# A change to a kernel

A Trainium2 kernel in raw Bass. Each change is traced through the code before it is run; then its result is given, and at the end why.

## The inputs

From the reference program:

~~~python
kernel_name = 'mk_gnn_resnorm_d2_gnn_r8_31c97c'
~~~

The reference program's inputs, by name, type and shape:

~~~text
x: float32 [12500, 64]
src: int32 [400000]
dst: int32 [400000]
edge_attr_64: float32 [400000, 64]
L0_gnn_u: float32 [16, 64]
L0_gnn_W1: float32 [128, 64]
L0_gnn_b1: float32 [64]
L0_gnn_g1: float32 [64]
L0_gnn_be1: float32 [64]
L0_gnn_W2: float32 [128, 64]
L0_gnn_b2: float32 [64]
L0_gnn_g2: float32 [64]
L0_gnn_be2: float32 [64]
L1_gnn_W: float32 [64, 64]
L1_gnn_b: float32 [64]
L1_gnn_eps: float32 []
~~~

## The kernel

This version passes the check below. Parts that the changes do not touch are left out, as marked.

~~~python
import concourse.bass as bass
from concourse import mybir
from contextlib import ExitStack
class Chain:
    def __init__(self, engine, sem, base=0):
        self.engine, self.sem, self.base, self.n = engine, sem, base, 0
    def link(self, instruction):
        self.n += 1
        instruction.then_inc(self.sem, 1)
        self.engine.wait_ge(self.sem, self.base + self.n)
def reuse(engine, sem, n):
    if not (isinstance(n, int) and n == 0):
        engine.wait_ge(sem, n)
def at(k, each, offset):
    return k * each + offset
def wait_at(engine, sem, k, each, offset):
    if not isinstance(k, int) or k * each + offset > 0:
        engine.wait_ge(sem, k * each + offset)
# ... lines 19 to 25 left out
def gnn_kernel(nc, x, src, dst, edge, W1, b1, g1, be1, W2, b2, g2, be2, W3, b3, eps1, out):
# ... lines 27 to 31 left out
    AX = mybir.AxisListType.X
    ds = bass.ds
    P = 128
    NODES, D = x.shape
    EDGES = edge.shape[0]
    EPS = 1e-5
    TG = 5
    EG = TG * P
    S = 5
    G = EDGES // EG
    SB = G // S
    WIN = 48
    NW = -(-NODES // WIN)
    HC = TG * D
    NP = 125
    NT = NODES // NP
    CT = 4
    CN = CT * NP
    PT = S * CT
    PIECES = NT // PT
    CHUNKS = NT // CT
    TABLE_POOL = 3 * NODES // 4
    BODY = 4 * S
    BODIES = G // BODY
# ... lines 56 to 58 left out
    src_v = src.rearrange("(sb n) -> sb n", sb=SB)
    dst_v = dst.rearrange("(sb n) -> sb n", sb=SB)
    first_v = dst.rearrange("(o g n) -> o g n", o=1, n=EG)[:, :, 0]
    x_v = x.rearrange("(p t) c -> p t c", p=NP)
    out_v = out.rearrange("(p t) c -> p (t c)", p=NP)
    h_dram = nc.dram_tensor("h_scratch", (G, D, EG), fp32, kind="Internal").ap()
    x1_dram = nc.dram_tensor("x1_scratch", (NODES, D), fp32, kind="Internal").ap()
# ... lines 66 to 68 left out
    x1_v = x1_dram.rearrange("(p t) c -> p (t c)", p=NP)
    def col(v):
        return v.rearrange("(a b) -> a b", b=1)
    ctx = ExitStack()
    with ctx:
        def sb(where, name, shape, dt=fp32):
            return where.enter_context(nc.sbuf_tensor(name, shape, dt))
        in_use = []
        def sem(name):
            in_use.append(nc.alloc_semaphore(name))
            return in_use[-1]
# ... lines 80 to 85 left out
        steps = ctx.enter_context(nc.semaphore("steps"))
        def carry_wait(engine):
            engine.sem_inc(steps, 1)
        gathered_x = [ctx.enter_context(nc.semaphore(f"gathered_x{s}")) for s in range(2 * S)]
        gathered_x1 = [ctx.enter_context(nc.semaphore(f"gathered_x1{s}")) for s in range(2 * S)]
        gathered_general = ctx.enter_context(nc.semaphore("gathered_general"))
        table = sb(ctx, "table", [P, NODES + WIN])
        x_nodes = sb(ctx, "x_nodes", [NP, NT * D])
        src_idx = sb(ctx, "src_idx", [P, (SB + 1) * S * TG], int32)
        rel5 = sb(ctx, "rel5", [P, G, TG])
        base_all = sb(ctx, "base_all", [P, G])
        base_row = sb(ctx, "base_row", [1, SB, 8], int32)
        idx_ring = sb(ctx, "idx_ring", [P, S, TG], int32)
        ident = sb(ctx, "ident", [P, P])
        halves = sb(ctx, "halves", [P, P])
        window = sb(ctx, "window", [P, WIN])
# ... lines 102 to 108 stand in the diff
        b2c = sb(ctx, "b2c", [D, 1])
        g2c = sb(ctx, "g2c", [D, 1])
        be2c = sb(ctx, "be2c", [D, 1])
        b3row = sb(ctx, "b3row", [NP, D])
        eps1c = sb(ctx, "eps1c", [P, 1])
        eps_c = sb(ctx, "eps_c", [P, 1])
        scale_col = sb(ctx, "scale_col", [P, 1])
        shift_col = sb(ctx, "shift_col", [P, 1])
# ... lines 117 to 119 left out
        PS = ctx.enter_context(nc.psum_tensor("PS", [P, 8, 512], fp32))
# ... lines 121 to 124 left out
        table_t = table[:, 0:NODES].rearrange("f (p t) -> f t p", t=NT)
# ... lines 126 to 133 left out
        def all_bodies(engine, body):
            body(0, BODY)
            with engine.Fori(1, BODIES) as k:
                body(k, BODY)
            body(BODIES, G - BODIES * BODY)
# ... lines 139 to 146 left out
        def turn_chunk(pe, c, turned):
            for u in range(2):
                last = nc.tensor.transpose(PS[:, c % S, u * NP:(u + 1) * NP],
                                           x_nodes[:, (4 * c + 2 * u) * D:(4 * c + 2 * u + 2) * D],
                                           ident[0:NP, 0:NP])
            last.then_inc(turned, 1)
        def index_tiles(rows):
            return rows[:, :].bitcast(fp32).rearrange("sb (q p j) -> sb q j p", q=S, j=TG)
        def turn_indices(pe, n, q, tiles, put):
            for j in range(TG):
                to = banks(2 * (n % 2), 2, P, TG * P)[:, j * P:j * P + SB]
                last = nc.tensor.transpose(to, tiles[:, q, j, :], ident[0:SB, 0:SB])
            last.then_inc(put, 1)
# ... lines 160 to 163 left out
        s_x = sem("s_x")
        s_w = sem("s_w")
# ... lines 166 to 171 stand in the diff
            base_f = sb(here, "base_f", [1, G])
            ones_row = sb(here, "ones_row", [1, P])
            ones_col = sb(here, "ones_col", [P, 1])
            W3_sb = sb(here, "W3_sb", [D, 2, D])
            with ExitStack() as prep:
                src_rows = sb(prep, "src_rows", [SB, S * EG], int32)
                iota_i = sb(prep, "iota_i", [P, WIN], int32)
                s_src = sem("s_src")
# ... lines 180 to 184 left out
                pieces_put = sem("pieces_put")
                pieces_taken = sem("pieces_taken")
# ... lines 187 to 196 stand in the diff
                                       (b1c[0:D, :], col(b1)), (b1c[D:P, :], col(b1)),
                                       (g1c[0:D, :], col(g1)), (g1c[D:P, :], col(g1)),
                                       (be1c[0:D, :], col(be1)), (be1c[D:P, :], col(be1)),
                                       (W2_sb[:, :], W2), (b2c[:, :], col(b2)), (g2c[:, :], col(g2)),
                                       (be2c[:, :], col(be2)), (b3row[:, :], b3.partition_broadcast(NP)),
                                       (eps_c[:, :], eps1.partition_broadcast(P))):
                            act.dma_start(to, of).then_inc(s_w, 16)
                    @block.gpsimd
                    def _(pool):
# ... lines 206 to 220 left out
                    def _(pe):
                        pe.wait_ge(s_ident, 1)
                        for q in range(S):
                            pe.wait_ge(src_float, q + 1)
                            if q >= 2:
                                pe.wait_ge(pieces_taken, q - 1)
                            turn_indices(pe, q, q, index_tiles(src_rows), pieces_put)
# ... lines 228 to 234 stand in the diff
                        dve.wait_ge(s_const, 1)
                        for q in range(S):
                            dve.wait_ge(pieces_put, q + 1)
                            take_indices(q, q, src_idx[:, 0:G * TG]).then_inc(pieces_taken, 1)
                        dve.wait_ge(pieces_taken, S)
                        nc.vector.tensor_copy(idx_flat, src_idx[:, 0:S * TG])
# ... lines 241 to 243 left out
            flag_f = sb(here, "flag_f", [1, 1])
            RING = 2 * S
# ... lines 246 to 253 stand in the diff
            ones_bf = sb(here, "ones_bf", [P, D], bf16)
            hot = sb(here, "hot_a", [P, 5, 2, TG, WIN], bf16)
# ... lines 256 to 270 left out
            zt_taken = sem("zt_taken")
            dense_done = sem("dense_done")
# ... lines 273 to 278 stand in the diff
            var_put = sem("var_put")
            var_sb = sem("var_sb")
# ... lines 281 to 286 left out
            with nc.Block() as block:
                @block.sync
                def _(sp):
                    def body(k, slots):
# ... lines 291 to 298 stand in the diff
                        r = g % RING
                        if g >= RING:
                            pool.wait_ge(rows_done, g + 1 - RING)
                            carry_wait(pool)
# ... lines 303 to 308 left out
                    pool.wait_ge(count_added, G)
                    pool.dma_start(counts_dram.rearrange("(o n) -> o n", o=1), table[D:D + 1, 0:NODES]).then_inc(counts_out, 16)
                    pool.wait_ge(counts_out, 16)
                @block.tensor
                def _(pe):
# ... lines 314 to 319 left out
                    for c in range(0, G, 512):
                        n = min(512, G - c)
                        last = nc.tensor.matmul(PS[:, 4 + c // 512, 0:n], ones_row[:, :],
                                                base_f[0:1, c:c + n], start=True, stop=True)
                    last.then_inc(base_put, 1)
# ... lines 325 to 331 left out
                    def turn_rows(k, s):
                        r = s % RING
                        wait_at(pe, zt_taken, k, BODY, s - 1)
                        pe.wait_ge(e_loaded[r], at(k, 32, 16 * (s // RING) + 16))
                        pe.wait_ge(gathered[r], at(k, 32 * TG, 16 * TG * (s // RING) + 16 * TG))
                        for j in range(TG):
                            last = nc.tensor.transpose(banks(2 * (s % 2), 2, P, EG)[:, j * P:(j + 1) * P],
                                                       Z[:, r, j, :], ident[:, :])
                        last.then_inc(rows_done, 1)
                    def dense(k, s, alone):
                        q, ab = s // 2, s % 2
                        bank = 4 + 2 * (q % 2)
                        pe.wait_ge(zt_taken, at(k, BODY, s + 1))
# ... lines 345 to 352 left out
                        pe.wait_ge(hot_ready, at(k, BODY, s + 1))
                        for j in range(TG):
                            last = nc.tensor.matmul(PS[0:D, bank + ab, HC:HC + WIN], ones_bf[:, :],
                                                    hot[:, q % 5, ab, j, :], start=(j == 0), stop=(j == TG - 1))
                        last.then_inc(dense_done, 1)
                    def body(k, slots):
                        for s in range(slots):
# ... lines 360 to 366 stand in the diff
                            pe.wait_ge(xT_odd, c + 1 - S)
                        turn_chunk(pe, c, x_turned)
# ... lines 369 to 371 left out
                    all_bodies(pe, body)
                    pe.wait_ge(count_added, G)
                    pe.wait_ge(h_ready, PAIRS + 1)
                    pe.wait_ge(mean_in, 1)
# ... lines 376 to 381 left out
                def _(act):
                    def store(k, q):
                        act.wait_ge(h_ready, at(k, 10, q + 1))
                        act.dma_start(h_dram[ds(at(k, BODY, 2 * q), 2)].rearrange("g f c -> (g f) c"),
                                      h_ring[:, q % 5, :]).then_inc(h_stored[q % 5], 16)
                    def body(k, slots):
                        for s in range(slots):
                            act.wait_ge(rows_done, at(k, BODY, s + 1))
                            wait_at(act, dense_done, k, BODY, s - 1)
                            act.activation(ZT[:, s % 2, :], banks(2 * (s % 2), 2, P, EG), ACT.Copy).then_inc(zt_taken, 1)
                            if s % 2 == 1 and not (isinstance(k, int) and k == 0 and s == 1):
                                store(k, s // 2 - 1)
                    for c in range(CHUNKS):
                        act.wait_ge(x_turned, c + 1)
                        act.activation(turned_to(c, 0), turned_put(c, 0), ACT.Copy).then_inc(xT_even, 1)
                    all_bodies(act, body)
                    store(BODIES, 1)
                    act.wait_ge(h_ready, PAIRS + 1)
                    act.dma_start(h_dram[G - 1], h_ring[0:D, 2, :]).then_inc(h_stored[2], 16)
# ... lines 401 to 403 left out
                        act.wait_ge(h_stored[q], 16 * len(range(q, PAIRS + 1, 5)))
                @block.vector
# ... lines 406 to 412 stand in the diff
                    nc.vector.tensor_copy(base_f[:, :], base_in[:, :]).then_inc(first_float, 1)
                    for q in range(S):
# ... lines 415 to 418 left out
                    chain.link(nc.vector.tensor_copy(base_all[:, :], banks(4, 2, P, G)))
                    chain.link(nc.vector.tensor_tensor(
# ... lines 421 to 423 left out
                    nc.vector.reduce_max(most[:, :], rel_flat, AX)
                    chain.link(nc.vector.tensor_reduce(least[:, :], rel_flat, AX, ALU.min))
                    chain.link(nc.vector.tensor_scalar(most[:, :], most[:, :], float(WIN - 1), None, ALU.is_gt))
                    chain.link(nc.vector.tensor_scalar(least[:, :], least[:, :], 0.0, None, ALU.is_lt))
                    nc.vector.tensor_tensor(bad[:, :], most[:, :], least[:, :], ALU.add).then_inc(bad_ready, 1)
                    for c in (0, D):
                        last = nc.vector.tensor_tensor(halves[:, c:c + D], ident[:, 0:D], ident[:, D:P], ALU.add)
# ... lines 431 to 437 stand in the diff
                    dve.wait_ge(s_w, 16 * WEIGHTS)
                    def one_hot(k, s):
                        wait_at(dve, dense_done, k, BODY, s + 1 - 10)
                        nc.vector.tensor_tensor(
                            hot[:, s // 2 % 5, s % 2, :, :], window[:, :].unsqueeze(1).to_broadcast([P, TG, WIN]),
                            rel5[:, ds(at(k, BODY, s), 1), :].rearrange("p g t -> p (g t)").unsqueeze(2)
                            .to_broadcast([P, TG, WIN]), ALU.is_equal).then_inc(hot_ready, 1)
                    def count(k, s, firsts):
                        wait_at(dve, count_added, k, BODY, s)
                        nc.vector.tensor_tensor(table[D:P, ds(firsts[s % S], WIN)], table[D:P, ds(firsts[s % S], WIN)],
                                                PS[0:D, 4 + s % 4, HC:HC + WIN], ALU.add).then_inc(count_added, 1)
                    def pair(k, q, firsts):
# ... lines 450 to 456 stand in the diff
                        wait_at(dve, h_stored[q % 5], k, 32, 16 * (q // 5))
# ... lines 458 to 463 stand in the diff
                            for t in range(-(-2 * q // S), (2 * q + 1) // S + 1):
                                firsts[t] = load_pair_windows(dve, at(k, 4, t), t % 2)
                            one_hot(k, 2 * q + 2)
                            pair(k, q, firsts)
                            if 2 * q + 3 < slots or slots == BODY:
                                one_hot(k, 2 * q + 3)
                        if slots < BODY:
# ... lines 471 to 482 stand in the diff
                    one_hot(0, 0)
# ... lines 484 to 491 stand in the diff
                    chain.link(nc.vector.tensor_tensor(off[:, :], off[:, :], off[:, :], ALU.mult))
                    nc.vector.tensor_tensor(var[:, :], moments[:, 1:2], off[:, :], ALU.add).then_inc(var_in, 1)
# ... lines 494 to 496 left out
                    chain.link(nc.vector.reciprocal(scale_col[:, :], var[:, :]))
                    chain.link(nc.vector.tensor_tensor(scale_col[:, :], scale_col[:, :], g1c[:, :], ALU.mult))
                    chain.link(nc.vector.tensor_tensor(mean[:, :], mean[:, :], b1c[:, :], ALU.add))
# ... lines 500 to 509 left out
        def pass_b(here):
# ... lines 511 to 528 left out
            DVE_TILES = 2
            BEHIND = 2
            def turned_rows(q, by_act):
                bank, tiles = 2 * (q % 2) + by_act, TG - DVE_TILES if by_act else DVE_TILES
                return PS[:, bank, 0:tiles * P].rearrange("p (j a c) -> p j a c", j=tiles, a=2)
            with nc.Block() as block:
                @block.sync
                def _(sp):
                    def body(k, slots):
                        for q in range(slots // 2):
                            wait_at(sp, silu_done, k, 10, q + 1 - 5)
                            sp.dma_start(hT[:, q % 5, :], h_dram[ds(at(k, BODY, 2 * q), 2)].rearrange("g f c -> (g f) c")
                                         ).then_inc(h_loaded[q % 5], 16)
                    all_bodies(sp, body)
                    sp.wait_ge(silu_done, PAIRS + 1 - 5)
                    sp.dma_start(hT[0:D, 2, :], h_dram[G - 1]).then_inc(h_loaded[2], 16)
                @block.scalar
                def _(act):
# ... lines 547 to 556 left out
                    def body(k, slots):
                        for q in range(slots // 2):
                            silu(k, q + 1, D if slots < BODY and q + 1 == slots // 2 else P)
                            take(k, q, 2)
                        if slots < BODY:
                            take(k, slots // 2, 1)
# ... lines 563 to 565 left out
                def _(pe):
                    def turn_rows(k, q, parts):
# ... lines 568 to 570 left out
                        for j in range(TG):
                            by_act = int(j >= DVE_TILES)
                            n = j - by_act * DVE_TILES
                            last = nc.tensor.transpose(PS[:, 2 * (q % 2) + by_act, n * P:n * P + parts],
                                                       mT[0:parts, q % 5, j * P:(j + 1) * P], ident[0:parts, 0:parts])
                        last.then_inc(turned, 1)
                    def segment_sum(k, q, slots):
                        for j in range(TG):
                            last = nc.tensor.matmul(
# ... lines 580 to 583 left out
                    def body(k, slots):
# ... lines 585 to 600 left out
                def _(dve):
# ... lines 602 to 653 left out
                def _(pool):
                    nc.gpsimd.memset(table[D:P, :], 0.0).then_inc(sums_cleared, 1)
                    pool.dma_start(counts[:, :], counts_dram.rearrange("(p t) -> p t", p=NP)).then_inc(counts_in, 16)
                    pool.wait_ge(shares_made, 1)
                    pool.dma_start(shares_dram.rearrange("(p t) -> p t", p=NP), counts[:, :]).then_inc(shares_out, 16)
                    pool.wait_ge(shares_out, 16)
                    load_shares(pool, 0, 2, shares, shares_in)
                    pool.wait_ge(shares_in, 32)
# ... lines 662 to 671 left out
        with ExitStack() as here:
# ... lines 673 to 695 left out
            with nc.Block() as block:
# ... lines 697 to 717 left out
                def _(act):
                    with act.If(act.value_load(flag[0:1, 0:1], min_val=0, max_val=1) > 0):
                        act.sem_inc(silu_done, 1)
                        with act.Fori(0, G) as g:
                            act.wait_ge(h_in, g * 16 + 16)
                            act.wait_ge(turned, g + 1)
                            act.activation(silu_slot[:, :], h_slot[:, :], ACT.Silu, bias=shift_col[0:D, :],
                                           scale=scale_col[0:D, :]).then_inc(silu_done, 1)
                @block.tensor
                def _(pe):
                    with pe.If(pe.value_load(flag[0:1, 0:1], min_val=0, max_val=1) > 0):
# ... lines 729 to 731 left out
                        with pe.Fori(0, G) as g:
# ... lines 733 to 735 left out
                            for j in range(TG):
                                last = nc.tensor.transpose(PS[:, 2, j * D:(j + 1) * D],
# ... lines 738 to 741 left out
                            with pe.Fori(0, NW) as w:
                                pe.wait_ge(hot_ready, g * NW + w + 1)
                                pe.wait_ge(added, g * NW + w + 1)
                                for j in range(TG):
                                    last = nc.tensor.matmul(PS[:, 1, 0:WIN], msg[:, j, :], hot[:, j, :],
# ... lines 747 to 749 left out
                def _(dve):
# ... lines 751 to 785 left out
        def piece(i):
            return x3[:, i * PT:(i + 1) * PT, :]
        def halves_of(put, i):
            return put[0:NP, 3 * (i % 2):3 * (i % 2) + 3, :].rearrange("p b c -> p (b c)")[:, 0:PT * D].rearrange(
                "p (t c) -> p t c", c=D)
        def centre(dve, i, chain, other, mean, z_ready, centered):
# ... lines 792 to 796 left out
            nc.vector.tensor_tensor(z, z, mean[:, :].unsqueeze(2).to_broadcast(wide_z),
                                    ALU.subtract).then_inc(centered, 1)
            dve.wait_ge(centered, i + 1)
        def moment(dve, i, square, var, squared, var_ready):
            dve.wait_ge(squared, i + 1)
            nc.vector.reduce_sum(var[:, i * PT:(i + 1) * PT], square[:, i % 2, :, :], AX).then_inc(var_ready, 1)
        def squares(act, i, square, centered, squared, var_ready):
# ... lines 804 to 806 left out
            act.activation(square[:, i % 2, :, :], piece(i), ACT.Square).then_inc(squared, 1)
        def shares_of(var, i):
            return var[:, i * PT:(i + 1) * PT].unsqueeze(2).to_broadcast(wide_z)
        clear_semaphores()
        with ExitStack() as here:
            later_shares = sb(here, "later_shares", [P, 2, QUARTER])
            stats = sb(here, "stats_n", [D, CHUNKS * 6])
            moments = sb(here, "moments_n", [D, 2])
# ... lines 815 to 818 left out
            var_z = sb(here, "var_z_n", [NP, NT])
# ... lines 820 to 841 left out
            x1_stored = sem("x1_stored")
            POOL_PIECES = 2
            with nc.Block() as block:
                @block.sync
                def _(sp):
                    for i in range(PIECES):
                        if i < POOL_PIECES:
# ... lines 849 to 857 stand in the diff
                        load_shares(pool, n, n + 1, later_shares[:, n - 2:n - 1, :], shares_in[n - 2])
                    sums = table[D:P, 2 * QUARTER:3 * QUARTER]
                    pool.wait_ge(shares_in[0], 16)
                    nc.gpsimd.tensor_tensor(sums, sums, later_shares[D:P, 0, :], ALU.mult).then_inc(last_mean_done, 1)
                    pool.wait_ge(h2_put, CHUNKS)
                    nc.gpsimd.memset(table[D:P, :], 0.0).then_inc(sums_cleared, 1)
                    pool.wait_ge(sums_cleared, 1)
                    for i in range(POOL_PIECES):
# ... lines 866 to 868 left out
                        nc.gpsimd.tensor_tensor(piece(i), piece(i), shares_of(var_z, i),
                                                ALU.mult).then_inc(x1_by_pool, 1)
                @block.tensor
                def _(pe):
                    pe.wait_ge(means_done, 3)
                    pe.wait_ge(last_mean_done, 1)
                    def turn(i):
# ... lines 876 to 883 stand in the diff
                        turn(i)
                    pe.wait_ge(h2_ready, CHUNKS)
                    for i in range(PIECES):
                        if i >= 2:
                            pe.wait_ge(n_z_ready, i - 1)
                        for s in range(S):
                            pe.wait_ge(act_ready[s], i + 1)
                            for t in range(CT):
                                last = nc.tensor.transpose(halves_of(PS, i)[:, s * CT + t, :],
                                                           act_ring[:, s, t * NP:(t + 1) * NP], ident[0:D, 0:D])
                            last.then_inc(act_turned[s], 1)
                @block.scalar
                def _(act):
                    def turn(i):
# ... lines 898 to 905 stand in the diff
                        turn(i)
                    act.wait_ge(var2_in, 1)
                    act.activation(root[:, :], moments[:, 1:2], ACT.Sqrt, bias=epsP[0:D, :]).then_inc(root2, 1)
                    act.wait_ge(bn2_ready, 1)
                    def silu(i):
                        for s in range(S):
                            reuse(act, act_turned[s], i)
                            carry_wait(act)
# ... lines 914 to 916 left out
                    def deviation(first, end):
                        act.wait_ge(n_var_ready, end)
                        act.activation(var_z[:, first * PT:end * PT], var_z[:, first * PT:end * PT], ACT.Sqrt,
                                       bias=epsP[0:NP, :], scale=1.0 / D).then_inc(n_root_done, 1)
# ... lines 921 to 929 left out
                def _(dve):
                    nc.vector.tensor_scalar(eps1c[:, :], eps_c[:, :], 1.0, None, ALU.add)
                    for n in (0, 1, 3):
                        sums = table[D:P, n * QUARTER:(n + 1) * QUARTER]
                        if n == 3:
                            dve.wait_ge(shares_in[1], 16)
                        nc.vector.tensor_tensor(sums, sums, (later_shares[D:P, 1, :] if n == 3 else shares[D:P, n, :]),
                                                ALU.mult).then_inc(means_done, 1)
                    def turn(i):
# ... lines 939 to 945 stand in the diff
                        turn(i)
                    dve.wait_ge(h2_stats, CHUNKS)
                    nc.vector.bn_aggr(moments[:, :], stats[:, :]).then_inc(var2_in, 1)
                    dve.wait_ge(root2, 1)
                    chain = Chain(dve, n_chain)
                    chain.link(nc.vector.reciprocal(root[:, :], root[:, :]))
                    chain.link(nc.vector.tensor_tensor(scale2[:, :], root[:, :], g2c[:, :], ALU.mult))
                    chain.link(nc.vector.tensor_tensor(root[:, :], moments[:, 0:1], scale2[:, :], ALU.mult))
                    nc.vector.tensor_tensor(shift2[:, :], be2c[:, :], root[:, :], ALU.subtract).then_inc(bn2_ready, 1)
# ... lines 955 to 958 left out
                    def x1_piece(i):
                        nc.vector.tensor_tensor(piece(i), piece(i), shares_of(var_z, i), ALU.mult).then_inc(x1_by_dve, 1)
# ... lines 961 to 966 left out
                    dve.sem_inc(n_shares, POOL_PIECES)
# ... lines 968 to 976 left out
        with ExitStack() as here:
            RING = 2 * S
            E = sb(here, "E", [P, RING, TG, D])
            X = sb(here, "X", [P, RING, TG, D])
            AHEAD = 3
            SUMS = 4
# ... lines 983 to 994 left out
            with nc.Block() as block:
                @block.sync
                def _(sp):
                    def load(k, s):
                        wait_at(sp, sum_put, k, BODY, s + 1 - RING)
                        sp.dma_start(E[:, s % RING, :, :], edge_v[at(k, BODY, s)]).then_inc(e_loaded[s % RING], 16)
                    def body(k, slots):
                        for s in range(slots):
                            load(k, s)
                    all_bodies(sp, body)
                @block.gpsimd
                def _(pool):
                    for g in range(G):
                        r = g % RING
                        if g >= RING:
                            pool.wait_ge(sum_put, g + 1 - RING)
                            carry_wait(pool)
                        for j in range(TG):
                            n = g * TG + j
                            nc.gpsimd.indirect_dma_start(
                                out=X[:, r, j, :], out_offset=None, in_=x1_dram,
                                in_offset=bass.IndirectOffsetOnAxis(ap=src_idx[:, n:n + 1], axis=0)
                            ).then_inc(gathered[r], 16)
                @block.tensor
                def _(pe):
# ... lines 1020 to 1028 left out
                    def segment_sum(k, s):
# ... lines 1030 to 1032 left out
                        for j in range(TG):
                            last = nc.tensor.matmul(PS[D:P, SUMS + s % SUMS, 0:WIN], msg[:, s % RING, j, :], hot[:, s % RING, j, :],
                                                    start=(j == 0), stop=(j == TG - 1))
                        last.then_inc(summed, 1)
                    def body(k, slots):
                        for s in range(slots):
                            if not (slots < BODY and s + AHEAD >= slots):
                                edge_sum(k, s + AHEAD)
                            segment_sum(k, s)
# ... lines 1042 to 1052 left out
                def _(act):
                    def body(k, slots):
                        for s in range(slots):
                            act.wait_ge(sum_put, at(k, BODY, s + 1))
                            wait_at(act, summed, k, BODY, s + 1 - RING)
                            act.activation(msg[:, s % RING, :, :].rearrange("p t c -> p (t c)"), PS[:, s % SUMS, 0:HC],
                                           ACT.Relu).then_inc(msg_ready, 1)
                    for c in range(CHUNKS):
                        act.wait_ge(x1_turned, c + 1)
                        act.activation(turned_to(c, 0), turned_put(c, 0), ACT.Identity,
                                       scale=eps1c[0:D, :]).then_inc(x1T_even, 1)
                    all_bodies(act, body)
                @block.vector
                def _(dve):
# ... lines 1067 to 1077 left out
                    def body(k, slots):
                        for s in range(slots):
                            if s % S == 0:
                                load_windows(dve, at(k, 4, s // S))
                                firsts = windows_of_turn(dve)
                            if not (slots < BODY and s + AHEAD >= slots):
                                one_hot(k, s + AHEAD)
                            add(k, s, firsts[s % S])
# ... lines 1086 to 1092 left out
        with ExitStack() as here:
            E = sb(here, "E_g", [P, TG, D])
            X = sb(here, "X_g", [P, TG, D])
# ... lines 1096 to 1108 left out
            with nc.Block() as block:
                @block.sync
                def _(sp):
                    with sp.If(sp.value_load(flag[0:1, 0:1], min_val=0, max_val=1) > 0):
                        with sp.Fori(0, G) as g:
                            sp.wait_ge(msg_ready, g + 1)
                            sp.dma_start(E[:, :, :], edge_v[g]).then_inc(e_in, 16)
                @block.gpsimd
                def _(pool):
                    with pool.If(pool.value_load(flag[0:1, 0:1], min_val=0, max_val=1) > 0):
                        with pool.Fori(0, G) as g:
                            pool.wait_ge(idx_in, g + 1)
                            carry_wait(pool)
                            for j in range(TG):
                                nc.gpsimd.indirect_dma_start(
                                    out=X[:, j, :], out_offset=None, in_=x1_dram,
                                    in_offset=bass.IndirectOffsetOnAxis(ap=idx_ring[:, 0, j:j + 1], axis=0)
                                ).then_inc(rows_in, 16)
                @block.scalar
                def _(act):
                    with act.If(act.value_load(flag[0:1, 0:1], min_val=0, max_val=1) > 0):
                        act.sem_inc(msg_ready, 1)
                        with act.Fori(0, G) as g:
                            act.wait_ge(sum_in, g + 1)
                            act.wait_ge(added, g * NW + 1)
                            act.activation(msg[:, :, :], E[:, :, :], ACT.Relu).then_inc(msg_ready, 1)
                @block.tensor
                def _(pe):
                    with pe.If(pe.value_load(flag[0:1, 0:1], min_val=0, max_val=1) > 0):
                        pe.sem_inc(summed, 1)
                        with pe.Fori(0, G) as g:
                            pe.wait_ge(msg_ready, g + 2)
                            carry_wait(pe)
                            with pe.Fori(0, NW) as w:
                                pe.wait_ge(hot_ready, g * NW + w + 1)
                                pe.wait_ge(added, g * NW + w + 1)
                                for j in range(TG):
                                    last = nc.tensor.matmul(PS[D:P, 1, 0:WIN], msg[:, j, :], hot[:, j, :],
                                                            start=(j == 0), stop=(j == TG - 1))
                                last.then_inc(summed, 1)
                @block.vector
                def _(dve):
                    with dve.If(dve.value_load(flag[0:1, 0:1], min_val=0, max_val=1) > 0):
                        dve.sem_inc(added, 1)
                        dve.sem_inc(moved_on, 1)
                        with dve.Fori(0, G) as g:
                            nc.vector.tensor_copy(idx_ring[:, 0, :], src_idx[:, ds(g * TG, TG)]).then_inc(idx_in, 1)
                            dve.wait_ge(e_in, g * 16 + 16)
                            dve.wait_ge(rows_in, g * (16 * TG) + 16 * TG)
                            nc.vector.tensor_tensor(E[:, :, :], X[:, :, :], E[:, :, :], ALU.add).then_inc(sum_in, 1)
# ... lines 1159 to 1162 left out
                            carry_wait(dve)
                            with dve.Fori(0, NW) as w:
# ... lines 1165 to 1171 left out
                                nc.vector.tensor_scalar(cur[:, 0, :], cur[:, 0, :], -float(WIN), None,
                                                        ALU.add).then_inc(moved_on, 1)
                                dve.wait_ge(summed, g * NW + w + 2)
                                dve.wait_ge(added, g * NW + w + 1)
                                nc.vector.tensor_tensor(table[D:P, ds(w * WIN, WIN)], table[D:P, ds(w * WIN, WIN)],
                                                        PS[D:P, 1, 0:WIN], ALU.add).then_inc(added, 1)
        clear_semaphores()
        with ExitStack() as here:
# ... lines 1180 to 1182 left out
            var_z = sb(here, "var_z_o", [NP, NT])
# ... lines 1184 to 1187 left out
            o_z_ready = sem("o_z_ready")
            o_centered = sem("o_centered")
# ... lines 1190 to 1213 stand in the diff
                    def relu(i):
                        act.wait_ge(biased, i + 1)
                        act.activation(lin[:, i % 2, :, :], lin[:, i % 2, :, :], ACT.Relu).then_inc(relu_done, 1)
                    def root(i):
                        act.wait_ge(o_var_ready, i + 1)
                        act.activation(var_z[:, i * PT:(i + 1) * PT], var_z[:, i * PT:(i + 1) * PT], ACT.Sqrt,
                                       bias=epsP[0:NP, :], scale=1.0 / D).then_inc(o_root_done, 1)
# ... lines 1221 to 1227 left out
                    root(PIECES - 1)
                @block.vector
                def _(dve):
                    chain = Chain(dve, o_chain)
                    def bias(i):
                        dve.wait_ge(lin_put, i + 1)
                        nc.vector.tensor_tensor(lin[:, i % 2, :, :], halves_of(PS, i),
# ... lines 1235 to 1242 stand in the diff
                            bias(i + 1)
                        dve.wait_ge(relu_done, i + 1)
                        centre(dve, i, chain, lin[:, i % 2, :, :], mean_z, o_z_ready, o_centered)
                        if i >= 1:
                            moment(dve, i - 1, square, var_z, o_squared, o_var_ready)
# ... lines 1248 to 1271 left out
~~~

## The check

Each version is built for the chip and then run in the instruction-level simulator with its race detector on. The run must end, and the outputs must be finite and agree with the reference within bounds. A version can fail by a data race, a semaphore race, a deadlock, NaN or inf, wrong values, a read of memory that it has not written, or a refusal by the build. The simulator fills memory that was never written with NaN and refuses most reads of bytes that still belong to an earlier tile.

## Change 1, to the kernel above

~~~diff
--- before.py
+++ after.py
@@ -102,7 +102,7 @@
         flag = sb(ctx, "flag", [1, 1], int32)
         W1_sb = sb(ctx, "W1_sb", [2 * D, D])
         W2_sb = sb(ctx, "W2_sb", [2 * D, D])
-        W3T = sb(ctx, "W3T", [2 * D, D])
+        W3T = sb(ctx, "W3T", [2 * D, 2 * D])
         b1c = sb(ctx, "b1c", [P, 1])
         g1c = sb(ctx, "g1c", [P, 1])
         be1c = sb(ctx, "be1c", [P, 1])
@@ -166,6 +166,7 @@
         s_dst = sem("s_dst")
         s_first = sem("s_first")
         WEIGHTS = 15
+        ROWS = ((0, 112), (112, NP))
         with ExitStack() as here:
             dst_rows = sb(here, "dst_rows", [SB, S * EG], int32)
             base_in = sb(here, "base_in", [1, G], int32)
@@ -187,10 +188,11 @@
                 with nc.Block() as block:
                     @block.sync
                     def _(sp):
-                        sp.dma_start(src_rows[:, :], src_v).then_inc(s_src, 16)
-                        sp.dma_start(dst_rows[:, :], dst_v).then_inc(s_dst, 16)
+                        for a, b in ROWS:
+                            sp.dma_start(src_rows[a:b, :], src_v[a:b, :]).then_inc(s_src, 16)
+                        for a, b in ROWS:
+                            sp.dma_start(dst_rows[a:b, :], dst_v[a:b, :]).then_inc(s_dst, 16)
                         sp.dma_start(base_in[:, :], first_v, allow_slow_non_contiguous=True).then_inc(s_first, 16)
-                        sp.dma_start(x_nodes[:, :], x_v.rearrange("p t c -> p (t c)")).then_inc(s_x, 16)
                     @block.scalar
                     def _(act):
                         for to, of in ((W3_sb[:, 0, :], W3), (W3_sb[:, 1, :], W3), (W1_sb[:, :], W1),
@@ -228,7 +230,7 @@
                     @block.vector
                     def _(dve):
                         nc.vector.memset(table[:, TABLE_POOL:], 0.0)
-                        dve.wait_ge(s_src, 16)
+                        dve.wait_ge(s_src, 32)
                         for q in range(S):
                             part = src_rows[:, q * EG:(q + 1) * EG]
                             nc.vector.tensor_copy(part.bitcast(fp32), part).then_inc(src_float, 1)
@@ -246,8 +248,13 @@
             Z = sb(here, "Z", [P, RING, TG, 2 * D])
             ZT = sb(here, "ZT", [P, 2, EG])
             h_ring = sb(here, "h_ring", [P, 5, EG])
-            stats = sb(here, "stats", [P, G * 6])
+            stats = sb(here, "stats", [P, BODY * 6])
             moments = sb(here, "moments", [P, 2])
+            now_moments = sb(here, "now_moments", [P, 2])
+            body_moments = sb(here, "body_moments", [P, BODIES, 2])
+            over_bodies = sb(here, "over_bodies", [P, 8])
+            tail_moments = sb(here, "tail_moments", [P, 2])
+            body_var = sb(here, "body_var", [P, 1])
             mean = sb(here, "mean", [P, 1])
             off = sb(here, "off", [P, 1])
             var = sb(here, "var", [P, 1])
@@ -273,6 +280,8 @@
             h_ready = sem("h_ready")
             h_stored = [sem(f"h_stored{q}") for q in range(5)]
             stats_done = sem("stats_done")
+            body_known = sem("body_known")
+            body_aggregated = sem("body_aggregated")
             mean_in = sem("mean_in")
             mean_put = sem("mean_put")
             var_in = sem("var_in")
@@ -291,8 +300,13 @@
                         for s in range(slots):
                             wait_at(sp, rows_done, k, BODY, s + 1 - RING)
                             sp.dma_start(Z[:, s % RING, :, D:2 * D], edge_v[at(k, BODY, s)]).then_inc(e_loaded[s % RING], 16)
-                    all_bodies(sp, body)
-                    sp.wait_ge(s_x, 16)
+                    body(0, BODY)
+                    for a, b in ROWS:
+                        sp.dma_start(x_nodes[a:b, :], x_v[a:b, :, :].rearrange("p t c -> p (t c)")).then_inc(s_x, 16)
+                    with sp.Fori(1, BODIES) as k:
+                        body(k, BODY)
+                    body(BODIES, G - BODIES * BODY)
+                    sp.wait_ge(s_x, 32)
                 @block.gpsimd
                 def _(pool):
                     for g in range(G):
@@ -360,7 +374,7 @@
                             if not (slots < BODY and s == slots - 1):
                                 turn_rows(k, s + 1)
                             dense(k, s, slots < BODY and s == slots - 1)
-                    pe.wait_ge(s_x, 16)
+                    pe.wait_ge(s_x, 32)
                     for c in range(CHUNKS):
                         if c >= S:
                             pe.wait_ge(xT_even, c + 1 - S)
@@ -406,7 +420,7 @@
                 def _(dve):
                     chain = Chain(dve, prep_chain)
                     nc.vector.memset(ones_bf[:, :], 1.0)
-                    dve.wait_ge(s_dst, 16)
+                    dve.wait_ge(s_dst, 32)
                     nc.vector.tensor_copy(dst_rows[:, :].bitcast(fp32), dst_rows[:, :]).then_inc(dst_float, 1)
                     dve.wait_ge(s_first, 16)
                     nc.vector.tensor_copy(base_row[:, :, 0:S], base_in[:, :].rearrange("o (sb q) -> o sb q", q=S))
@@ -431,7 +445,8 @@
                     chain.link(last)
                     nc.vector.tensor_scalar(halves[:, :], halves[:, :], 0.5, None, ALU.mult)
                     dve.wait_ge(w3_put, 1)
-                    nc.vector.tensor_copy(W3T[:, :], PS[:, 6, 0:D])
+                    for c in (0, D):
+                        nc.vector.tensor_copy(W3T[:, c:c + D], PS[:, 6, 0:D])
                     dve.wait_ge(bad_sum, 1)
                     chain.link(nc.vector.tensor_scalar(flag_f[:, :], PS[0:1, 7, 0:1], 0.0, None, ALU.is_gt))
                     nc.vector.tensor_copy(flag[:, :], flag_f[:, :]).then_inc(windows_ready, 1)
@@ -450,7 +465,7 @@
                         bank = 4 + 2 * (q % 2)
                         dve.wait_ge(dense_done, at(k, BODY, 2 * q + 2))
                         for c in range(2):
-                            nc.vector.bn_stats(stats[:, ds(at(k, 120, 12 * q + 6 * c), 6)],
+                            nc.vector.bn_stats(stats[:, 12 * q + 6 * c:12 * q + 6 * c + 6],
                                                PS[:, bank + c, 0:HC]).then_inc(stats_done, 1)
                         for s in (2 * q, 2 * q + 1):
                             count(k, s, firsts[s // S])
@@ -458,6 +473,14 @@
                         nc.vector.tensor_scalar(h_ring[:, q % 5, :].rearrange("p (c e) -> p c e", c=2),
                                                 PS[:, bank:bank + 2, 0:HC], b1c[:, :], None,
                                                 ALU.add).then_inc(h_ready, 1)
+                    def aggregate(k):
+                        dve.wait_ge(stats_done, at(k, BODY, BODY))
+                        wait_at(dve, body_known, k, 1, 0)
+                        carry_wait(dve)
+                        nc.vector.bn_aggr(now_moments[:, :], stats[:, :]).then_inc(body_aggregated, 1)
+                        dve.wait_ge(body_aggregated, at(k, 1, 1))
+                        nc.vector.tensor_copy(body_moments[:, ds(k, 1), :].rearrange("p o c -> p (o c)"),
+                                              now_moments[:, :]).then_inc(body_known, 1)
                     def body(k, slots):
                         firsts = {}
                         for q in range(slots // 2):
@@ -471,12 +494,14 @@
                             q = slots // 2
                             bank = 4 + 2 * (q % 2)
                             dve.wait_ge(dense_done, G)
-                            nc.vector.bn_stats(stats[:, 6 * (G - 1):6 * G], PS[:, bank, 0:HC]).then_inc(stats_done, 1)
+                            nc.vector.bn_stats(stats[:, 6 * (slots - 1):6 * slots], PS[:, bank, 0:HC]).then_inc(stats_done, 1)
                             count(k, 2 * q, firsts[0])
                             dve.wait_ge(h_stored[q % 5], 32 * k)
                             nc.vector.tensor_scalar(h_ring[0:D, q % 5, :].rearrange("p (c e) -> p c e", c=2),
                                                     PS[0:D, bank:bank + 2, 0:HC], b1c[0:D, :], None,
                                                     ALU.add).then_inc(h_ready, 1)
+                        else:
+                            aggregate(k)
                     for c in range(CHUNKS):
                         dve.wait_ge(x_turned, c + 1)
                         nc.vector.tensor_copy(turned_to(c, 1), turned_put(c, 1)).then_inc(xT_odd, 1)
@@ -484,8 +509,25 @@
                     one_hot(0, 1)
                     all_bodies(dve, body)
                     chain = Chain(dve, a_chain)
+                    in_bodies = BODIES * BODY / G
+                    in_tail = 1.0 - in_bodies
+                    dve.wait_ge(body_known, BODIES)
+                    nc.vector.bn_stats(over_bodies[:, 0:6], body_moments[:, :, 0])
+                    chain.link(nc.vector.reduce_sum(body_var[:, :], body_moments[:, :, 1], AX))
+                    nc.vector.bn_aggr(over_bodies[:, 6:8], over_bodies[:, 0:6])
                     dve.wait_ge(stats_done, G)
-                    nc.vector.bn_aggr(moments[:, :], stats[:, :]).then_inc(mean_in, 1)
+                    chain.link(nc.vector.bn_aggr(tail_moments[:, :], stats[:, 0:6 * (G - BODIES * BODY)]))
+                    nc.vector.tensor_scalar(body_var[:, :], body_var[:, :], 1.0 / BODIES, over_bodies[:, 7:8],
+                                            ALU.mult, ALU.add)
+                    chain.link(nc.vector.tensor_tensor(off[:, :], tail_moments[:, 0:1], over_bodies[:, 6:7], ALU.subtract))
+                    nc.vector.tensor_scalar(moments[:, 0:1], off[:, :], in_tail, over_bodies[:, 6:7],
+                                            ALU.mult, ALU.add).then_inc(mean_in, 1)
+                    chain.link(nc.vector.tensor_tensor(off[:, :], off[:, :], off[:, :], ALU.mult))
+                    chain.link(nc.vector.tensor_scalar(off[:, :], off[:, :], in_bodies, tail_moments[:, 1:2],
+                                                       ALU.mult, ALU.add))
+                    chain.link(nc.vector.tensor_scalar(off[:, :], off[:, :], in_tail, None, ALU.mult))
+                    chain.link(nc.vector.tensor_scalar(moments[:, 1:2], body_var[:, :], in_bodies, off[:, :],
+                                                       ALU.mult, ALU.add))
                     dve.wait_ge(mean_put, 1)
                     chain.link(nc.vector.tensor_copy(mean[:, :], PS[:, 6, 0:1]))
                     chain.link(nc.vector.tensor_tensor(off[:, :], moments[:, 0:1], mean[:, :], ALU.subtract))
@@ -849,9 +891,10 @@
                             sp.wait_ge(x1_by_pool, i + 1)
                         else:
                             sp.wait_ge(x1_by_dve, i + 1 - POOL_PIECES)
-                        sp.dma_start(x1_v[:, i * PT * D:(i + 1) * PT * D],
-                                     x_nodes[:, i * PT * D:(i + 1) * PT * D]).then_inc(x1_stored, 16)
-                    sp.wait_ge(x1_stored, 16 * PIECES)
+                        for a, b in ROWS:
+                            sp.dma_start(x1_v[a:b, i * PT * D:(i + 1) * PT * D],
+                                         x_nodes[a:b, i * PT * D:(i + 1) * PT * D]).then_inc(x1_stored, 16)
+                    sp.wait_ge(x1_stored, 32 * PIECES)
                 @block.gpsimd
                 def _(pool):
                     for n in (2, 3):
@@ -876,8 +919,7 @@
                         for s in range(S):
                             if not isinstance(i, int):
                                 pe.wait_ge(h2_ready, (i - 1) * S + s + 1)
-                            nc.tensor.matmul(PS[0:D, s, 0:CN].rearrange("f (t p) -> f t p", t=CT),
-                                             W2_sb[:, :], table_t[:, ds((i * S + s) * CT, CT), :],
+                            nc.tensor.matmul(PS[0:D, s, 0:CN], W2_sb[:, :], table[:, ds((i * S + s) * CN, CN)],
                                              start=True, stop=True).then_inc(h2_put, 1)
                     turn(0)
                     with pe.Fori(1, PIECES) as i:
@@ -898,8 +940,7 @@
                         for s in range(S):
                             act.wait_ge(h2_put, i * S + s + 1)
                             carry_wait(act)
-                            act.activation(table_t[0:D, ds((i * S + s) * CT, CT), :],
-                                           PS[0:D, s, 0:CN].rearrange("f (t p) -> f t p", t=CT),
+                            act.activation(table[0:D, ds((i * S + s) * CN, CN)], PS[0:D, s, 0:CN],
                                            ACT.Identity, bias=b2c[:, :]).then_inc(h2_ready, 1)
                     turn(0)
                     with act.Fori(1, PIECES) as i:
@@ -939,7 +980,7 @@
                         for s in range(S):
                             k = i * S + s
                             dve.wait_ge(h2_ready, k + 1)
-                            nc.vector.bn_stats(stats[:, ds(k * 6, 6)], table_t[0:D, ds(k * CT, CT), :]
+                            nc.vector.bn_stats(stats[:, ds(k * 6, 6)], table[0:D, ds(k * CN, CN)]
                                                ).then_inc(h2_stats, 1)
                     turn(0)
                     with dve.Fori(1, PIECES) as i:
@@ -1190,24 +1231,39 @@
             o_squared = sem("o_squared")
             o_var_ready = sem("o_var_ready")
             o_root_done = sem("o_root_done")
-            y_ready = sem("y_ready")
+            o_shares = sem("o_shares")
+            y_by_pool = sem("y_by_pool")
+            y_by_dve = sem("y_by_dve")
+            POOL_PIECES = 3
             y_stored = sem("y_stored")
             with nc.Block() as block:
                 @block.sync
                 def _(sp):
                     for i in range(PIECES):
-                        sp.wait_ge(y_ready, i + 1)
-                        sp.dma_start(out_v[:, i * PT * D:(i + 1) * PT * D],
-                                     x_nodes[:, i * PT * D:(i + 1) * PT * D]).then_inc(y_stored, 16)
-                    sp.wait_ge(y_stored, 16 * PIECES)
+                        if i < POOL_PIECES:
+                            sp.wait_ge(y_by_pool, i + 1)
+                        else:
+                            sp.wait_ge(y_by_dve, i + 1 - POOL_PIECES)
+                        for a, b in ROWS:
+                            sp.dma_start(out_v[a:b, i * PT * D:(i + 1) * PT * D],
+                                         x_nodes[a:b, i * PT * D:(i + 1) * PT * D]).then_inc(y_stored, 16)
+                    sp.wait_ge(y_stored, 32 * PIECES)
+                @block.gpsimd
+                def _(pool):
+                    for i in range(POOL_PIECES):
+                        pool.wait_ge(o_shares, i + 1)
+                        if i:
+                            pool.wait_ge(y_by_pool, i)
+                        nc.gpsimd.tensor_tensor(piece(i), piece(i), shares_of(var_z, i), ALU.mult).then_inc(y_by_pool, 1)
                 @block.tensor
                 def _(pe):
                     for i in range(PIECES):
                         if i >= 2:
                             pe.wait_ge(biased, i - 1)
                         for t in range(PT):
-                            last = nc.tensor.matmul(halves_of(PS, i)[:, t, :], table_t[:, i * PT + t, :], W3T[:, :],
-                                                    start=True, stop=True)
+                            columns = D if t % 8 == 7 else 2 * D
+                            last = nc.tensor.matmul(PS[0:NP, 3 * (i % 2) + t // 8, t % 8 * D:t % 8 * D + columns],
+                                                    table_t[:, i * PT + t, :], W3T[:, 0:columns], start=True, stop=True)
                         last.then_inc(lin_put, 1)
                 @block.scalar
                 def _(act):
@@ -1235,8 +1291,12 @@
                                                 b3row[:, :].unsqueeze(1).to_broadcast(wide_z), ALU.add).then_inc(biased, 1)
                     def finish(i):
                         dve.wait_ge(o_root_done, i + 1)
-                        chain.link(nc.vector.reciprocal(var_z[:, i * PT:(i + 1) * PT], var_z[:, i * PT:(i + 1) * PT]))
-                        nc.vector.tensor_tensor(piece(i), piece(i), shares_of(var_z, i), ALU.mult).then_inc(y_ready, 1)
+                        part = var_z[:, i * PT:(i + 1) * PT]
+                        if i < POOL_PIECES:
+                            nc.vector.reciprocal(part, part).then_inc(o_shares, 1)
+                        else:
+                            chain.link(nc.vector.reciprocal(part, part))
+                            nc.vector.tensor_tensor(piece(i), piece(i), shares_of(var_z, i), ALU.mult).then_inc(y_by_dve, 1)
                     bias(0)
                     for i in range(PIECES):
                         if i + 1 < PIECES:
~~~

### Trace

1. The diff in order.
   - `W3T` grows to [2D, 2D]. `ROWS = ((0, 112), (112, NP))` is added.
   - The `src_rows` and `dst_rows` loads are split in two, and the waits on `s_src` and `s_dst` become 32. The `x_nodes` load leaves the preparation block.
   - `stats` shrinks to BODY * 6 columns. `now_moments`, `body_moments`, `over_bodies`, `tail_moments` and `body_var` are new, with semaphores `body_known` and `body_aggregated`.
   - On sync, `body(0, BODY)` runs first, then two `x_nodes` loads on `s_x`, then the loop and the tail. Both waits on `s_x` become 32.
   - `W3T` is filled by two copies from PSUM bank 6.
   - Vector statistics are aggregated per body and combined at the end.
   - The x1 store is split, with a wait of 32 * PIECES.
   - The h2 matmul, activation and bn_stats use natural columns of `table`.
   - In the last phase, gpsimd multiplies three pieces (`o_shares`, `y_by_pool`, `y_by_dve`), stores are split, and matmuls are up to 128 columns wide.

2. Sizes. `S = 5`, `TG = 5`, `BODY = 4 * S` = 20, and RING in pass A is `2 * S` = 10. D is 64, since `ident[:, 0:D]` and `ident[:, D:P]` halve 128, so HC = 320. `src_rows[112:125]` must match SB rows, so SB = 125 is the value the split is made for, giving G = 625, BODIES = 31 and a tail of 5. That fits `h_ring[0:D, 2, :]`, because slots // 2 = 2. `x_v` has NP = 125 partitions, so ROWS covers it.

3. Split index loads. Can a wait pass early? Each pair adds 16 + 16 and the wait is for the full 32, which needs every increment of both DMAs. The Trainium skill (DMA page) says that the full count means that the data has landed. `dve.wait_ge(s_src, 32)` and `dve.wait_ge(s_dst, 32)` close this for the printed readers.

4. Where `x_nodes` is now loaded. The sync stream of pass A is: `body(0, BODY)`, then the `x_nodes` DMAs with `.then_inc(s_x, 16)`. Inside the body, each slot does `wait_at(sp, rows_done, k, BODY, s + 1 - RING)` before its E load. With k = 0:
   - s = 0: offset -9, no wait.
   - s = 9: offset 0, and `k * each + offset > 0` is false, so no wait.
   - s = 10: offset 1, so sync waits for `rows_done >= 1`.
   - s = 19: waits for `rows_done >= 10`.
   Ten edge loads are issued freely. The eleventh, and everything behind it on sync, needs `rows_done >= 1`. The `x_nodes` DMAs stand behind s = 19 and therefore need ten increments.

5. Who increments `rows_done`? The printed increment is in the tensor engine's `turn_rows(k, s)`: `last.then_inc(rows_done, 1)`. When is `turn_rows` first called? The tensor stream first runs the omitted lines 314 to 319, the base matmuls (`base_put`) and the omitted lines 325 to 331, which come before `def turn_rows`. Then come the definitions of `turn_rows`, `dense` and `body`. The first statement after `def body` is `pe.wait_ge(s_x, 32)`, at function level and not inside `body`. Next come the CHUNKS loop with `turn_chunk(pe, c, x_turned)`, omitted lines 369 to 371, and `all_bodies(pe, body)`.
   Lines 345 to 352 are omitted inside `dense`, which itself is called only from `body`. No call of `turn_rows` can precede the wait, since its definition is followed only by definitions up to it.

6. Can `s_x` reach 32 another way? The diff removes `sp.dma_start(x_nodes[:, :], ...).then_inc(s_x, 16)` from the preparation block. The printed increments that remain are the two DMAs after `body(0, BODY)`, which together give exactly 32, the number both waits ask for. A third source would not fit that total.
   Can another engine free slot 10? Gpsimd itself waits `rows_done >= g + 1 - RING` at g = 10. Scalar first waits `x_turned >= c + 1`, which comes from `turn_chunk` behind the same tensor wait. Vector waits on `x_turned` before `one_hot(0, 0)`. None of them supplies `rows_done` or `s_x`.
   The cycle is: sync at s = 10 waits for `rows_done >= 1`; tensor waits for `s_x >= 32` before any row is turned; `s_x` is raised only by sync after s = 19. `s_x` stays at 0 and `rows_done` stays at 0. This holds on every schedule. In the old version the x load was issued in the earlier block, so sync's position in the body did not matter.

7. Statistics. Is `stats` overwritten before aggregation? `aggregate(k)` waits `stats_done >= 20k + 20`, and then `body_aggregated >= k + 1`, before the next body's bn_stats on the same queue. At k = 0, `body_known` is not waited on; at k = 1 it needs 1, and one has been added. `body_moments` is written for k = 0..30 and read after `body_known >= 31`. The tail fills 30 columns and reads `6 * (625 - 620)` = 30. The combination is mean = m_b + in_tail * (m_t - m_b), and variance = in_bodies * v_b + in_tail * (v_t + in_bodies * d^2), the right pooled formula. `over_bodies` is written in columns 0:6 and then 6:8, each before being read.

8. Natural column order in h2. The matmul reads `table[:, ds(k * 500, 500)]` and the activation writes the same 500 columns in place after `h2_put`. The map is per column, so every node keeps its place for later `table_t` readers, and tensor waits for `h2_ready >= CHUNKS` before the later transposes. 500 fp32 columns fit one 512-column bank.

9. Wide matmul of the last phase. Does a 128-column output cross a bank? t % 8 = 6 starts at 384 and ends at 512; t % 8 = 7 starts at 448 with 64 columns, also ending at 512. The surplus 64 columns of tile t are overwritten by tile t + 1 with `start=True`, since matmuls complete in program order (Trainium skill, TensorE page). Tile 19 ends at column 320 of its third bank, and its surplus is not read by `halves_of`. `W3T` columns D:2D are written by the second copy. Legal.

10. Gpsimd multiplications. `piece(i)` and `var_z` are both SBUF. `pool.wait_ge(o_shares, i + 1)` follows the reciprocal, and the store waits for `y_by_pool >= i + 1` for i = 0..2, then `y_by_dve >= i - 2`. Ordered. The x1 store adds 32 per piece and waits for 32 * PIECES, which agrees.

11. Weighing. Steps 3 and 7 to 10 close. Steps 4 to 6 leave a wait cycle between sync and tensor in pass A, ahead of all the later changes and independent of timing. The omitted lines cannot place a `turn_rows` call before the `s_x` wait. The forecast is that the run stops with sync held at slot 10, tensor held on `s_x`, and the other engines behind them.

Verdict before the run: it deadlocks (chance of passing: 3 in 100).

### Result

The version deadlocked.

~~~text
DeadlockException: Deadlock detected!
simulate(): machine quiescent with 49 timeline(s) still parked — deadlock:
  core 0 I-11044: parked on SemWait { wait: SyncWait { sync_type: semaphore, id: 122, ant_name: Some("s_x"), wait_mode: sem_ge_imm, wait_value: Some(32), wait_reg: None }, receive_overhead_ns: 29 }
  core 0 I-12015: parked on SemWait { wait: SyncWait { sync_type: semaphore, id: 175, ant_name: Some("x_turned"), wait_mode: sem_ge_imm, wait_value: Some(1), wait_reg: None }, receive_overhead_ns: 8 }
[cut]
~~~

## Trying a fix

Steps 4 to 6 found this: I-11044 is parked on `s_x` for 32, and I-12015 on `x_turned` for 1 behind it; the message is cut. A repair must issue both `x_nodes` loads before sync first waits on `rows_done`; ahead of `body(0, BODY)` keeps them out of preparation.

~~~diff
--- before.py
+++ after.py
@@ -301,10 +301,7 @@
                             wait_at(sp, rows_done, k, BODY, s + 1 - RING)
                             sp.dma_start(Z[:, s % RING, :, D:2 * D], edge_v[at(k, BODY, s)]).then_inc(e_loaded[s % RING], 16)
-                    body(0, BODY)
                     for a, b in ROWS:
                         sp.dma_start(x_nodes[a:b, :], x_v[a:b, :, :].rearrange("p t c -> p (t c)")).then_inc(s_x, 16)
-                    with sp.Fori(1, BODIES) as k:
-                        body(k, BODY)
-                    body(BODIES, G - BODIES * BODY)
+                    all_bodies(sp, body)
                     sp.wait_ge(s_x, 32)
                 @block.gpsimd
~~~

Both loads now go out with no wait before them, so `s_x` reaches 32 and tensor can turn the chunks and then the rows that free slot 10. The count stays 32, and no tile changes size. The remaining risk is a fault that the early stop hid: the pooled statistics, the wide last matmul or the gpsimd pieces. The printed waits and ranges of these agree, so a pass is likely. Chance of passing: 87 in 100.

The patched version passed the check.

The run confirms that the deadlock is gone and that no hidden fault stops the simulated check; the patched version was not run on a chip. The patch cures the fault. It gives up issuing the first edge loads ahead of the `x_nodes` loads on sync. "A repair must issue both `x_nodes` loads before sync first waits on `rows_done`" is too strong: scalar could issue them before its first wait on `x_turned`.

## Why change 1 failed

The deciding rule comes from the code's own waits: an engine's queue reaches a DMA only after the waits that stand before it. The Trainium skill (DMA page) adds that a DMA's semaphore wait happens on the issuing sequencer before dispatch. Before the change, the `x_nodes` load stood in the preparation block, ahead of every `rows_done` wait of pass A. A chip would hang too (not run).

The trace in hindsight. The trace's verdict was right, and steps 4 to 6 decided it. The message confirms parked waits on `s_x` and `x_turned`. Its printed part shows neither sync's wait nor the semaphore values.

Step 2's SB = 125 is inferred from ROWS and not printed. The patched version keeps the changes that steps 3 and 7 to 10 closed, and it passes, so the simulator raises no objection to them. No run tested them alone, and the pass settles nothing about a chip.

To carry over. When a load is moved later in one engine's queue, find every wait that now stands before it, including the waits inside a loop. Check that none of them depends, directly or through other engines, on the moved load.
